# Order of the VectorE stages in the pipelined join between the two attention blocks

A Trainium2 kernel in raw Bass, reviewed for correctness before it was run.

## The reference

~~~python
import numpy as np
import jax
import jax.numpy as jnp
def _softmax(x, axis=-1):
    return jax.nn.softmax(x, axis=axis)
def _gelu(x):
    return jax.nn.gelu(x, approximate=True)
def _silu(x):
    return jax.nn.silu(x)
def _sigmoid(x):
    return jax.nn.sigmoid(x)
def _layernorm(x, axis=-1, eps=1e-05):
    m = jnp.mean(x, axis=axis, keepdims=True)
    v = jnp.var(x, axis=axis, keepdims=True)
    return (x - m) / jnp.sqrt(v + eps)
def _scatter_add(tgt, idx, src, axis=0):
    return tgt.at[idx].add(src)
def _segment_sum(src, seg, n):
    return jax.ops.segment_sum(src, seg, n)
kernel_name = 'mk_sandwich_d1_jaxref_r8_a1e629'
def setup_inputs(seed: int=0):
    np.random.seed(seed)
    _w = jnp.asarray
    def _L0_attn_setup():
        import jax, jax.numpy as jnp
        import numpy as np
        D_MODEL = 256
        N_HEADS = 16
        D_HEAD = D_MODEL // N_HEADS
        key = jax.random.key(seed)
        ks = jax.random.split(key, 5)
        s = 0.02
        return {'x': jax.random.normal(ks[0], (4, 256, D_MODEL), dtype=jnp.float32), 'Wq': jax.random.normal(ks[1], (D_MODEL, D_MODEL), dtype=jnp.float32) * s, 'Wk': jax.random.normal(ks[2], (D_MODEL, D_MODEL), dtype=jnp.float32) * s, 'Wv': jax.random.normal(ks[3], (D_MODEL, D_MODEL), dtype=jnp.float32) * s, 'Wo': jax.random.normal(ks[4], (D_MODEL, D_MODEL), dtype=jnp.float32) * s}
    _L0_attn_in = _L0_attn_setup()
    def _L0_ffn_setup():
        import jax, jax.numpy as jnp
        import numpy as np
        H = 256
        NH = 32
        KVH = 4
        HD = 128
        E = 32
        TOPK = 8
        I = 128
        EPS = 1e-05
        THETA = 10000.0
        def _rmsnorm(x, w, eps=EPS):
            xf = x.astype(jnp.float32)
            var = jnp.mean(xf * xf, axis=-1, keepdims=True)
            return (w * (xf * jax.lax.rsqrt(var + eps))).astype(x.dtype)
        def _rope(x, pos):
            d = x.shape[-1]
            inv_freq = 1.0 / THETA ** (jnp.arange(0, d, 2, dtype=jnp.float32) / d)
            ang = pos.astype(jnp.float32)[:, None] * inv_freq[None, :]
            cos = jnp.cos(ang)[None, :, None, :]
            sin = jnp.sin(ang)[None, :, None, :]
            x1, x2 = jnp.split(x, 2, axis=-1)
            return jnp.concatenate([x1 * cos - x2 * sin, x1 * sin + x2 * cos], axis=-1)
        key = jax.random.key(seed)
        ks = jax.random.split(key, 16)
        s = 0.02
        n = lambda k, shape: jax.random.normal(k, shape, dtype=jnp.float32) * s
        return {'hidden_states': jax.random.normal(ks[0], (1, 64, H), dtype=jnp.float32), 'ln1_w': jnp.ones((H,), jnp.float32), 'ln2_w': jnp.ones((H,), jnp.float32), 'Wq': n(ks[1], (H, NH * HD)), 'Wk': n(ks[2], (H, KVH * HD)), 'Wv': n(ks[3], (H, KVH * HD)), 'Wo': n(ks[4], (NH * HD, H)), 'Wr': n(ks[5], (H, E)), 'expert_bias': jax.random.normal(ks[6], (E,), dtype=jnp.float32) * 0.1, 'Wg': n(ks[7], (E, H, I)), 'Wu': n(ks[8], (E, H, I)), 'Wd': n(ks[9], (E, I, H)), 'Wsg': n(ks[10], (H, I)), 'Wsu': n(ks[11], (H, I)), 'Wsd': n(ks[12], (I, H))}
    _L0_ffn_in = _L0_ffn_setup()
    _d = {'L0_attn_x': _L0_attn_in['x'], 'L0_attn_Wq': _L0_attn_in['Wq'], 'L0_attn_Wk': _L0_attn_in['Wk'], 'L0_attn_Wv': _L0_attn_in['Wv'], 'L0_attn_Wo': _L0_attn_in['Wo'], 'L0_ffn_ln1_w': _L0_ffn_in['ln1_w'], 'L0_ffn_ln2_w': _L0_ffn_in['ln2_w'], 'L0_ffn_Wq': _L0_ffn_in['Wq'], 'L0_ffn_Wk': _L0_ffn_in['Wk'], 'L0_ffn_Wv': _L0_ffn_in['Wv'], 'L0_ffn_Wo': _L0_ffn_in['Wo'], 'L0_ffn_Wr': _L0_ffn_in['Wr'], 'L0_ffn_expert_bias': _L0_ffn_in['expert_bias'], 'L0_ffn_Wg': _L0_ffn_in['Wg'], 'L0_ffn_Wu': _L0_ffn_in['Wu'], 'L0_ffn_Wd': _L0_ffn_in['Wd'], 'L0_ffn_Wsg': _L0_ffn_in['Wsg'], 'L0_ffn_Wsu': _L0_ffn_in['Wsu'], 'L0_ffn_Wsd': _L0_ffn_in['Wsd']}
    _x0 = _d['L0_attn_x']
    _d['L0_attn_x'] = jax.random.normal(jax.random.fold_in(jax.random.key(seed), 1), (4, 256, 256), dtype=_x0.dtype)
    del _x0
    return _d
def reference(L0_attn_x, L0_attn_Wq, L0_attn_Wk, L0_attn_Wv, L0_attn_Wo, L0_ffn_ln1_w, L0_ffn_ln2_w, L0_ffn_Wq, L0_ffn_Wk, L0_ffn_Wv, L0_ffn_Wo, L0_ffn_Wr, L0_ffn_expert_bias, L0_ffn_Wg, L0_ffn_Wu, L0_ffn_Wd, L0_ffn_Wsg, L0_ffn_Wsu, L0_ffn_Wsd):
    def _L0_attn_ref(x, Wq, Wk, Wv, Wo):
        import jax, jax.numpy as jnp
        import numpy as np
        D_MODEL = 256
        N_HEADS = 16
        D_HEAD = D_MODEL // N_HEADS
        B, T, D = x.shape
        H, Dh = (N_HEADS, D_HEAD)
        q = (x @ Wq.T).reshape(B, T, H, Dh).transpose(0, 2, 1, 3)
        k = (x @ Wk.T).reshape(B, T, H, Dh).transpose(0, 2, 1, 3)
        v = (x @ Wv.T).reshape(B, T, H, Dh).transpose(0, 2, 1, 3)
        scale = Dh ** (-0.5)
        scores = jnp.einsum('bhqd,bhkd->bhqk', q, k) * scale
        causal = jnp.tril(jnp.ones((T, T), dtype=bool))
        scores = jnp.where(causal, scores, -jnp.inf)
        attn = jax.nn.softmax(scores, axis=-1)
        out = jnp.einsum('bhqk,bhkd->bhqd', attn, v)
        out = out.transpose(0, 2, 1, 3).reshape(B, T, D)
        return out @ Wo.T
    def _L0_ffn_ref(hidden_states, ln1_w, ln2_w, Wq, Wk, Wv, Wo, Wr, expert_bias, Wg, Wu, Wd, Wsg, Wsu, Wsd):
        import jax, jax.numpy as jnp
        import numpy as np
        H = 256
        NH = 32
        KVH = 4
        HD = 128
        E = 32
        TOPK = 8
        I = 128
        EPS = 1e-05
        THETA = 10000.0
        def _rmsnorm(x, w, eps=EPS):
            xf = x.astype(jnp.float32)
            var = jnp.mean(xf * xf, axis=-1, keepdims=True)
            return (w * (xf * jax.lax.rsqrt(var + eps))).astype(x.dtype)
        def _rope(x, pos):
            d = x.shape[-1]
            inv_freq = 1.0 / THETA ** (jnp.arange(0, d, 2, dtype=jnp.float32) / d)
            ang = pos.astype(jnp.float32)[:, None] * inv_freq[None, :]
            cos = jnp.cos(ang)[None, :, None, :]
            sin = jnp.sin(ang)[None, :, None, :]
            x1, x2 = jnp.split(x, 2, axis=-1)
            return jnp.concatenate([x1 * cos - x2 * sin, x1 * sin + x2 * cos], axis=-1)
        B, S, _ = hidden_states.shape
        resid = hidden_states
        h = _rmsnorm(hidden_states, ln1_w)
        pos = jnp.arange(S)
        q = (h @ Wq).reshape(B, S, NH, HD)
        k = (h @ Wk).reshape(B, S, KVH, HD)
        v = (h @ Wv).reshape(B, S, KVH, HD)
        q = _rope(q, pos)
        k = _rope(k, pos)
        rep = NH // KVH
        k = jnp.repeat(k, rep, axis=2)
        v = jnp.repeat(v, rep, axis=2)
        scores = jnp.einsum('bqhd,bkhd->bhqk', q, k) / jnp.sqrt(jnp.float32(HD))
        causal = jnp.tril(jnp.ones((S, S), dtype=bool))
        scores = jnp.where(causal[None, None], scores, jnp.float32(-1000000000.0))
        attn = jax.nn.softmax(scores, axis=-1)
        o = jnp.einsum('bhqk,bkhd->bqhd', attn, v).reshape(B, S, NH * HD) @ Wo
        x = resid + o
        resid = x
        h = _rmsnorm(x, ln2_w)
        t = h.reshape(-1, H)
        T = t.shape[0]
        router_scores = jax.nn.sigmoid(t @ Wr)
        _, idx = jax.lax.top_k(router_scores + expert_bias[None, :], TOPK)
        w = jnp.take_along_axis(router_scores, idx, axis=1)
        w = w / jnp.sum(w, axis=-1, keepdims=True)
        wfull = jnp.zeros((T, E), jnp.float32).at[jnp.arange(T)[:, None], idx].set(w)
        g = jnp.einsum('th,ehi->tei', t, Wg)
        u = jnp.einsum('th,ehi->tei', t, Wu)
        act = jax.nn.silu(g) * u
        moe = jnp.einsum('tei,te,eih->th', act, wfull, Wd)
        shared = jax.nn.silu(t @ Wsg) * (t @ Wsu) @ Wsd
        return resid + (moe + shared).reshape(B, S, H)
    x = L0_attn_x
    x = x + _layernorm(_L0_attn_ref(_layernorm(x, axis=-1), L0_attn_Wq, L0_attn_Wk, L0_attn_Wv, L0_attn_Wo), axis=-1)
    x = x + _layernorm(_L0_ffn_ref(_layernorm(x, axis=-1), L0_ffn_ln1_w, L0_ffn_ln2_w, L0_ffn_Wq, L0_ffn_Wk, L0_ffn_Wv, L0_ffn_Wo, L0_ffn_Wr, L0_ffn_expert_bias, L0_ffn_Wg, L0_ffn_Wu, L0_ffn_Wd, L0_ffn_Wsg, L0_ffn_Wsu, L0_ffn_Wsd), axis=-1)
    return x
_drawn_inputs = setup_inputs
def setup_inputs(seed=0):
    import zlib
    import numpy as np
    out = dict(_drawn_inputs(seed))
    spreads = {'L0_ffn_ln1_w': (1.0, 0.6), 'L0_ffn_ln2_w': (1.0, 0.6)}
    factors = {'L0_ffn_Wq': 8.0,
     'L0_ffn_Wk': 8.0,
     'L0_ffn_Wr': 8.0,
     'L0_ffn_expert_bias': 8.0,
     'L0_ffn_Wg': 8.0,
     'L0_ffn_Wu': 8.0,
     'L0_ffn_Wd': 8.0,
     'L0_ffn_Wsg': 8.0,
     'L0_ffn_Wsu': 8.0,
     'L0_ffn_Wsd': 8.0}
    for name, (base, spread) in spreads.items():
        noise = np.random.default_rng([zlib.crc32(name.encode()), seed]).standard_normal(out[name].shape)
        drawn = base * np.exp(spread * noise) if base else spread * noise
        out[name] = jnp.asarray(drawn.astype(out[name].dtype))
    for name, factor in factors.items():
        out[name] = (out[name] * factor).astype(out[name].dtype)
    return out
~~~

## The kernel before

This version deadlocked:

~~~text
DeadlockException: Deadlock detected!
simulate(): machine quiescent with 45 timeline(s) still parked — deadlock:
  core 0 I-2838: parked on SemWait { wait: SyncWait { sync_type: semaphore, id: 194, ant_name: Some("b_h_lo_done"), wait_mode: sem_ge_imm, wait_value: Some(4), wait_reg: None }, receive_overhead_ns: 0 }
  core 0 I-2915: parked on SemWait { wait: SyncWait { sync_type: semaphore, id: 190, ant_name: Some("b_ln_f_ready"), wait_mode: sem_ge_imm, wait_value: Some(2), wait_reg: None }, receive_overhead_ns: 35 }
  core 0 I-2916: parked on DeviceAcquire { device: Engine { engine: Pool, component: WAIT_STAGE }, role: OTHER, parts: DeviceParts { mask: 65535, mode: 0 } }
  core 0 I-2918: parked on DeviceAcquire { device: Engine { engine: Pool, component: WAIT_STAGE }, role: OTHER, parts: DeviceParts { mask: 65535, mode: 0 } }
  core 0 I-2920: parked on DeviceAcquire { device: Engine { engine: Pool, component: WAIT_STAGE }, role: OTHER, parts: DeviceParts { mask: 65535, mode: 0 } }
  core 0 I-2921: parked on DeviceAcquire { device: Engine { engine: Pool, component: WAIT_STAGE }, role: OTHER, parts: DeviceParts { mask: 65535, mode: 0 } }
  core 0 I-2923: parked on DeviceAcquire { device: Engine { engine: Pool, component: WAIT_STAGE }, role: OTHER, parts: DeviceParts { mask: 65535, mode: 0 } }
  core 0 I-2924: parked on DeviceAcquire { device: Engine { engine: Pool, component: WAIT_STAGE }, role: OTHER, parts: DeviceParts { mask: 65535, mode: 0 } }
[cut]
~~~

Parts that the change does not touch are left out, as marked.

~~~python
from contextlib import ExitStack
import numpy as np
import concourse.bass as bass
from concourse import mybir
F32 = mybir.dt.float32
F32R = mybir.dt.float32r
BF16 = mybir.dt.bfloat16
ALU = mybir.AluOpType
ACT = mybir.ActivationFunctionType
AX = mybir.AxisListType.X
PART = 128
NB, SEQ, D = 4, 256, 256
NC = D // PART
NTT = SEQ // PART
NT = NB * NTT
SLOT = 2 * NC * SEQ
EPS = 1e-5
NEG = -1e30
HPI, PAIRS = 8, 4
PCOLS = PART + SEQ
A_HEADS, A_DH = 16, 16
A_ITS = NB * A_HEADS // HPI
A_QKV = 3 * HPI * A_DH
STACK = 64
KV, DH = 4, 128
B_ITS = NB * KV
B_QKV = HPI * DH + 2 * DH
B_WQ = NC * B_QKV
B_WO = HPI * D
B_W = B_WQ + B_WO
WQUART = B_W // 4
NE, TOPK, FF = 32, 8, 128
EW = 2 * NC * FF + D
# ... lines 34 to 41 left out
class Machine:
# ... lines 43 to 46 left out
    def sb(self, name, shape, dt=F32, ctx=None):
        return (ctx or self.ctx).enter_context(self.nc.sbuf_tensor(self.tag + name, shape, dt))
    def sem(self, name, ctx=None):
        return (ctx or self.ctx).enter_context(self.nc.semaphore(self.tag + name))
class Norm:
    LN = (0,)
    RMS = (2,)
    LN_AND_RMS = (0, 1)
    def __init__(self, m, ctx, name, kinds=LN):
        self.m, self.kinds = m, kinds
        K = len(kinds)
# ... lines 58 to 95 left out
    def roots(self, act, b):
        den = self.den[:, :, NTT * b:NTT * (b + 1)]
        act.wait_ge(self.var_ready, b + 1)
        self.m.nc.scalar.activation(den, den, ACT.Sqrt).then_inc(self.root_ready, 1)
    def factors(self, dve, b):
        nc = self.m.nc
        lo, hi = NTT * b, NTT * (b + 1)
# ... lines 103 to 163 left out
def prepare(m, dram):
    nc = m.nc
    m.tag = "pre_"
    with ExitStack() as ctx:
        w_nat = m.sb("w_nat", [PART, 4, NC, D], ctx=ctx)
        norm = Norm(m, ctx, "ln_x")
        turn = Turn(m, ctx, "x", m.rows, m.act_t)
        sem = lambda name: m.sem(name, ctx=ctx)
        x_loaded = [sem(f"x_loaded{t}") for t in range(NT)]
# ... lines 173 to 224 left out
        def _(pe):
            pipeline(((0, lambda i: pe_weights(pe, i)), (1, lambda b: turn.tensor(pe, b))))
        def w_views(i, part):
            src = w_bank(i)
# ... lines 229 to 236 left out
        def act_rows(act, b):
            for t in range(NTT * b, NTT * (b + 1)):
                last = norm.apply(act, m.rows[:, t, :], m.x[:, t, :], t)
            last.then_inc(turn.rows_ready, 1)
        @block.scalar
        def _(act):
# ... lines 243 to 245 left out
            pipeline(((0, lambda b: norm.roots(act, b)), (0, lambda i: act_weights(act, i)),
                      (1, lambda b: turn.scalar(act, b)), (0, lambda b: act_rows(act, b))))
        def dve_weights(dve, i):
            dve.wait_ge(w_hi, i + 1)
# ... lines 250 to 257 left out
        def _(dve):
            arrived = lambda t: dve.wait_ge(x_loaded[t], 16)
            pipeline(((0, lambda b: norm.moments(dve, b, lambda t: m.x[:, t, :], arrived)),
                      (1, lambda b: turn.vector(dve, b)), (0, lambda b: norm.factors(dve, b)),
                      (0, lambda i: dve_weights(dve, i))))
class Attention:
    DRAIN = 5
    ITS = UNITS = 0
    UNROLL = 1
    LATE_NEXT = False
    QUERIES_LATE = None
    POOL_NORMALISES = False
# ... lines 270 to 307 left out
    COPIED = 3
# ... lines 309 to 339 left out
    def stage(self, it, p, lag):
        P = PAIRS * it + p - lag
# ... lines 342 to 495 left out
class AttentionA(Attention):
    ITS, UNITS = A_ITS, 4
    LATE_NEXT = True
    UNROLL = 2
    POOL_NORMALISES = True
# ... lines 501 to 736 left out
W_DMAS = 4
# ... lines 738 to 747 left out
class AttentionB(Attention):
    ITS, UNITS = B_ITS, 7
    KV0, KV1, Q00, Q01, KT, Q10, Q11 = range(7)
    schedule = ((KV0, KV1), (Q00, Q01), (KT,), (Q10, Q11))
    Q_OF = {Q00: (0, 0), Q01: (0, 1), Q10: (1, 0), Q11: (1, 1)}
    KV_OF = {KV0: 0, KV1: 1}
    ROT = {KV0: 0, KV1: 1, Q00: 2, Q01: 3, Q10: 4, Q11: 5}
    NROT = len(ROT)
# ... lines 756 to 778 left out
    BEHIND_STEP = {3: (KV0, KV1), 4: (Q00, Q01), 5: (KT, Q10, Q11)}
# ... lines 780 to 869 left out
        wait(dve, self.o_hi, P + 1)
        self.m.nc.vector.tensor_tensor(self.ot[:, p % 2, 1, :], self.m.o_ps[:],
                                       self.ot[:, p % 2, 0, :].bitcast(F32),
                                       ALU.subtract).then_inc(self.o_ready, 1)
    def act_values(self, act, it):
        wait(act, self.v_raw, NTT * (it + 1))
        wait(act, self.pv_done, PAIRS * it)
        self.m.nc.scalar.activation(self.v[:, 0, :, :].rearrange("p t n -> p (t n)"),
                                    self.values(it, 0, NTT), ACT.Copy).then_inc(self.v_hi, 1)
    def values(self, it, t, n):
        return self.v_row[:, bass.ds((it % 2) * (NTT * DH) + t * DH, n * DH)]
    def dve_values(self, dve, it):
        wait(dve, self.v_hi, it + 1)
        self.m.nc.vector.tensor_tensor(self.v[:, 1, :, :].rearrange("p t n -> p (t n)"),
                                       self.values(it, 0, NTT),
                                       self.v[:, 0, :, :].rearrange("p t n -> p (t n)").bitcast(F32),
                                       ALU.subtract).then_inc(self.v_ready, 1)
    def act_queries(self, act, it, p, P):
        wait(act, self.qt_full, P + 1)
        wait(act, self.s_full, 2 * P - 2)
        self.m.nc.scalar.activation(self.qt[:, p % 2, 0, :], self.m.qt_ps[:],
                                    ACT.Copy).then_inc(self.qt_hi, 1)
    def dve_queries(self, dve, it, p, P):
        wait(dve, self.qt_hi, P + 1)
        self.m.nc.vector.tensor_tensor(self.qt[:, p % 2, 1, :], self.m.qt_ps[:],
                                       self.qt[:, p % 2, 0, :].bitcast(F32),
                                       ALU.subtract).then_inc(self.qt_ready, 1)
    def act_unit(self, act, it, u):
        nc, m = self.m.nc, self.m
        wait(act, self.unit_full, self.UNITS * it + u + 1)
        if u == self.KT:
            wait(act, self.s_full, 2 * PAIRS * (it - 1))
            nc.scalar.activation(self.keys(it, 0, SEQ), m.pj_ps[:, 0:SEQ],
                                 ACT.Copy).then_inc(self.kt_hi, 1)
            return
        r = self.NROT * it + self.ROT[u]
        wait(act, self.rotated, r - 1)
        n = 4 * DH if u in self.Q_OF else DH
        if u in self.KV_OF:
            wait(act, self.v_ready, it - 1)
            nc.scalar.activation(self.values(it, self.KV_OF[u], 1), m.pj_ps[:, DH:2 * DH],
                                 ACT.Copy).then_inc(self.v_raw, 1)
        nc.scalar.activation(self.raw[:, self.ROT[u] % 2, 0:n], m.pj_ps[:, 0:n],
                             ACT.Copy).then_inc(self.raw_ready, 1)
        act.wait_ge(self.raw_ready, r + 1)
        act.sem_inc(self.unit_free, 1)
    def dve_unit(self, dve, it, u):
        nc, m = self.m.nc, self.m
        if u == self.KT:
            wait(dve, self.kt_hi, it + 1)
            nc.vector.tensor_tensor(self.keys(it, 1, SEQ), m.pj_ps[:, 0:SEQ],
                                    self.keys(it, 0, SEQ).bitcast(F32),
                                    ALU.subtract).then_inc(self.kt_ready, 1)
            wait(dve, self.kt_ready, it + 1)
            dve.sem_inc(self.unit_free, 1)
            return
        r = self.NROT * it + self.ROT[u]
        wait(dve, self.raw_ready, r + 1)
        wait(dve, self.rotated, r - 1)
        out, x, factor = self.rotation(u, self.cos_part, 0)
        nc.vector.tensor_tensor(out, x, factor, ALU.mult).then_inc(self.cos_ready, 1)
    def rotation(self, u, product, kind):
        par = self.ROT[u] % 2
        if u in self.Q_OF:
            (_, t), heads, table = self.Q_OF[u], 4, 0
        else:
            t, heads, table = self.KV_OF[u], 1, 2
        halves = lambda x: x[:, par, 0:heads * DH].rearrange("p (h a d) -> p h a d", h=heads, a=2)
        factor = self.m.rope[:, table + kind, t, :].rearrange("p (a d) -> p a d", a=2)
        factor = factor.unsqueeze(1).to_broadcast([PART, heads, 2, DH // 2])
        x = halves(self.raw)
        return halves(product), x[:, :, ::-1, :] if kind else x, factor
    def pool_unit(self, pool, it, u):
        if u == self.KT:
            return
        nc = self.m.nc
        r = self.NROT * it + self.ROT[u]
        par = self.ROT[u] % 2
        wait(pool, self.raw_ready, r + 1)
        wait(pool, self.rotated, r - 1)
        out, x, factor = self.rotation(u, self.sin_part, 1)
        nc.gpsimd.tensor_tensor(out, x, factor, ALU.mult).then_inc(self.sin_ready, 1)
        wait(pool, self.cos_ready, r + 1)
        wait(pool, self.sin_ready, r + 1)
        if u in self.Q_OF:
            half, t = self.Q_OF[u]
            wait(pool, self.qt_full, PAIRS * (it - 1) + 2 * half + 2)
            out, n = self.q_row[:, half, t, :], 4 * DH
        else:
            t = self.KV_OF[u]
            wait(pool, self.unit_full, self.UNITS * (it - 1) + self.KT + 1)
            out, n = self.k_row[:, t, :], DH
        nc.gpsimd.tensor_tensor(out, self.cos_part[:, par, 0:n], self.sin_part[:, par, 0:n],
                                ALU.add).then_inc(self.rotated, 1)
    def quarter(self, it, part=None):
        q = (it % NB) * WQUART
        if part is None:
            return self.w_raw[:, bass.ds(q, WQUART)]
        group = it // NB + 1
        return self.w[:, bass.ds((group % 2) * (2 * B_W) + q + part * B_W, WQUART)]
    def act_weights(self, act, it):
        if not self.more_weights(it):
            return
        wait(act, self.w_loaded, 16 * W_DMAS * (it // NB + 1))
        wait(act, self.w_done, PAIRS * (it - 2))
        self.m.nc.scalar.activation(self.quarter(it, 0), self.quarter(it), ACT.Copy).then_inc(self.w_hi, 1)
    def slot_pool(self, pool, it, p, units=True):
        if not self.stage(it, p, 0):
            return
        if units:
            for u in self.schedule[p]:
                self.pool_unit(pool, it + 1, u)
        if p == PAIRS - 2 and self.more_weights(it):
            wait(pool, self.w_hi, it + 1)
            self.m.nc.gpsimd.tensor_tensor(self.quarter(it, 1), self.quarter(it),
                                           self.quarter(it, 0).bitcast(F32),
                                           ALU.subtract).then_inc(self.w_ready, 1)
    def more_weights(self, it):
        return it < B_ITS - NB if isinstance(it, int) else self.splitting
    def build(self, dram):
        nc, m = self.m.nc, self.m
        middles = ((2, self.ITS - NB), (self.ITS - NB, self.ITS - 1))
        block = self.ctx.enter_context(nc.Block())
        @block.sync
        def _(sp):
            def load_weights(g):
                wait(sp, self.w_ready, 4 * g)
                for dst, src in group_weights(m, dram, g):
                    sp.dma_start(dst, src).then_inc(self.w_loaded, 16)
            def load_batch(it, b):
                if not (isinstance(it, int) and it == self.COPIED):
                    sp.wait_ge(self.unit_full, self.UNITS * it)
                sp.dma_start(self.src_t[:].bitcast(F32), m.act_t[:, b * SLOT:(b + 1) * SLOT].bitcast(F32),
                             ).then_inc(self.src_loaded, 16)
            load_weights(1)
            sp.wait_ge(self.join.turn.lo_done, NB)
            load_batch(3, 3)
            with sp.Fori(1, KV - 1) as g:
                load_batch(NB * g, 0)
                load_batch(NB * g + 1, 1)
                load_weights(g + 1)
                load_batch(NB * g + 2, 2)
                load_batch(NB * g + 3, 3)
            for b in range(NB):
                load_batch(NB * (KV - 1) + b, b)
            sp.wait_ge(self.src_loaded, 16 * (self.ITS - self.COPIED))
        @block.gpsimd
        def _(pool):
            pool.sem_inc(self.w_ready, 4)
            pipeline(self.join.gpsimd(pool))
            for u in range(self.UNITS):
                self.pool_unit(pool, 0, u)
            self.run(pool, self.slot_pool, middles)
        def behind(eng, unit):
            def work(s):
                for u in self.BEHIND_STEP.get(s, ()):
                    unit(eng, 0, u)
            return work
        @block.tensor
        def _(pe):
            turn = self.join.turn
            turn.tensor(pe, 0)
            turn.tensor(pe, 1)
            pe.wait_ge(turn.lo_done, 1)
            for s in (3, 4, 5):
                for u in self.BEHIND_STEP[s]:
                    self.pe_unit(pe, 0, u)
                if s < 5:
                    turn.tensor(pe, s - 1)
            self.pe_queries_t(pe, 0, 0, 0)
            pe.wait_ge(turn.lo_done, NB)
            self.run(pe, self.slot_pe, middles)
        @block.scalar
        def _(act):
            pipeline(self.join.scalar(act), behind(act, self.act_unit))
            self.act_queries(act, 0, 0, 0)
            self.run(act, self.slot_act, middles)
        @block.vector
        def _(dve):
            pipeline(self.join.vector(dve), behind(dve, self.dve_unit))
            self.dve_queries(dve, 0, 0, 0)
            dve.wait_ge(self.join.f_ready, NB)
            self.run(dve, self.slot_dve, middles)
class Join:
    def __init__(self, m, ctx, rows):
        self.m, self.rows = m, rows
        self.norm_a = Norm(m, ctx, "ln_a")
        self.norm_f = Norm(m, ctx, "ln_f", Norm.LN_AND_RMS)
        self.turn = Turn(m, ctx, "h", rows, m.act_t, weight=m.lnw[:, 0, :])
        self.acc = m.acc[:].rearrange("p (t d) -> p t d", t=NT)
        self.attn_ready = m.sem("attn_ready", ctx=ctx)
        self.x1_ready = m.sem("x1_ready", ctx=ctx)
        self.f_ready = m.sem("f_ready", ctx=ctx)
    def vector(self, dve):
        x, acc, norm_a, norm_f = self.m.x, self.acc, self.norm_a, self.norm_f
        def arrived(t):
            dve.wait_ge(self.x1_ready, t // NTT + 1)
        return ((0, lambda b: norm_a.moments(dve, b, lambda t: acc[:, t, :])),
                (1, lambda b: norm_f.moments(dve, b, lambda t: x[:, t, :], arrived)),
                (0, lambda b: norm_a.factors(dve, b)),
                (2, lambda b: self.turn.vector(dve, b)),
                (1, lambda b: norm_f.factors(dve, b)))
    def scalar(self, act):
        def attention(b):
            for t in range(NTT * b, NTT * (b + 1)):
                last = self.norm_a.apply(act, self.rows[:, t, :], self.acc[:, t, :], t)
            last.then_inc(self.attn_ready, 1)
        def ffn_input(b):
            for t in range(NTT * b, NTT * (b + 1)):
                last = self.norm_f.apply(act, self.rows[:, t, :], self.m.x[:, t, :], t, 1)
            last.then_inc(self.turn.rows_ready, 1)
        return ((0, lambda b: self.norm_a.roots(act, b)), (1, lambda b: self.norm_f.roots(act, b)),
                (0, attention), (1, ffn_input), (2, lambda b: self.turn.scalar(act, b)))
    def gpsimd(self, pool):
        m, nc, norm = self.m, self.m.nc, self.norm_f
        def add(b):
            pool.wait_ge(self.attn_ready, b + 1)
            rows = slice(NTT * b, NTT * (b + 1))
            nc.gpsimd.tensor_tensor(m.x[:, rows, :], m.x[:, rows, :], self.rows[:, rows, :],
                                    ALU.add).then_inc(self.x1_ready, 1)
        def residual(b):
            pool.wait_ge(norm.ready, b + 1)
            for t in range(NTT * b, NTT * (b + 1)):
                last = nc.gpsimd.tensor_scalar(self.acc[:, t, :], m.x[:, t, :],
                                               norm.factor[:, 0, t:t + 1], norm.shift[:, 0, t:t + 1],
                                               ALU.mult, ALU.add)
            last.then_inc(self.f_ready, 1)
        return ((0, add), (1, residual))
def experts(m, dram):
    nc = m.nc
    m.tag = "moe_"
    half = NT * PART // 2
    steps = 2 * (NE + 1)
    with ExitStack() as ctx:
        sb = lambda name, shape, dt=F32: m.sb(name, shape, dt, ctx=ctx)
        sem = lambda name: m.sem(name, ctx=ctx)
        wr_raw = sb("wr_raw", [PART, NC, NE])
        wr = sb("wr", [PART, 2, NC, NE], F32R)
        bias = sb("bias", [PART, NE])
        score = sb("score", [PART, NT, NE])
        biased = sb("biased", [PART, NT, NE])
        best = sb("best", [PART, NT, TOPK])
        struck = sb("struck", [PART, NT, NE])
        gate = sb("gate", [PART, NT, NE])
        gsum = sb("gsum", [PART, NT])
        gate_t = sb("gate_t", [NE, NT * PART])
        w_raw = [sb(f"w_raw{i}", [PART, EW]) for i in range(2)]
        w = [sb(f"w{i}", [PART, 2, EW], F32R) for i in range(2)]
        share = [sb(f"share{i}", [PART, NT * PART]) for i in range(2)]
        silu = [sb(f"silu{i}", [PART, half]) for i in range(2)]
        scaled = [sb(f"scaled{i}", [PART, half]) for i in range(2)]
        hidden = [sb(f"hidden{i}", [PART, half]) for i in range(2)]
        hid = [sb(f"hid{i}", [PART, 2, half], F32R) for i in range(2)]
        norm = Norm(m, ctx, "rms", Norm.RMS)
        turn = Turn(m, ctx, "h", m.rows, m.act_t, first_bank=4, weight=m.lnw[:, 1, :])
        final = Norm(m, ctx, "ln_o")
        wr_loaded, wr_hi, wr_ready = sem("wr_loaded"), sem("wr_hi"), sem("wr_ready")
        routed, sigmoid_done, route = sem("routed"), sem("sigmoid_done"), sem("route")
        gates_ready = sem("gates_ready")
        gate_turned, gate_copied, gate_out = sem("gate_turned"), sem("gate_copied"), sem("gate_out")
        w_loaded = [sem(f"w_loaded{i}") for i in range(2)]
        share_loaded = [sem(f"share_loaded{i}") for i in range(2)]
        ones_ready = sem("ones_ready")
        up_hi, up_ready = sem("up_hi"), sem("up_ready")
        dn_hi, dn_ready = sem("dn_hi"), sem("dn_ready")
        gu_full = sem("gu_full")
        silu_done = sem("silu_done")
        scaled_done = sem("scaled_done")
        hidden_done = sem("hidden_done")
        hid_hi = sem("hid_hi")
        hid_ready = sem("hid_ready")
        down_done = sem("down_done")
        ended = sem("ended")
        ln_done = sem("ln_done")
        added, last_added = sem("added"), sem("last_added")
        out_done = sem("out_done")
        acc = m.acc[:].rearrange("p (t d) -> p t d", t=NT)
        gu = [[m.banks[:, 2 * i + j, :] for j in range(2)] for i in range(2)]
        sums = m.banks[:, 4:8, :].rearrange("p k (a d) -> p (k a) d", a=2)
        act_b = m.act_t[:].rearrange("p (b n) -> p b n", b=NB)
        UP = 2 * NC * FF
        def tokens(part, c, t):
            at = part * NC * SEQ + c * SEQ + (t % NTT) * PART
            return act_b[:, t // NTT, at:at + PART]
        def half_tokens(part, c, n):
            at = part * NC * SEQ + c * SEQ
            return act_b[:, NB // 2 * n:NB // 2 * (n + 1), at:at + SEQ]
        def loads(e, par):
            raw = w_raw[par][:]
            gu_view = raw[:, 0:UP].rearrange("p (j c i) -> p j c i", j=2, c=NC)
            if isinstance(e, int) and e == 0:
                src = [dram[n].rearrange("(c p) i -> p c i", p=PART) for n in ("wsg", "wsu")]
                down = dram["wsd"]
            else:
                src = [dram[n][bass.ds(e - 1, 1), :, :].rearrange("e (c p) i -> p (e c) i", p=PART)
                       for n in ("wg", "wu")]
                down = dram["wd"][bass.ds(e - 1, 1), :, :].rearrange("e p d -> p (e d)")
            return [(gu_view[:, 0, :, :], src[0]), (gu_view[:, 1, :, :], src[1]), (raw[:, UP:EW], down)]
        block = ctx.enter_context(nc.Block())
        @block.sync
        def _(sp):
            def load(e, par):
                wait(sp, dn_ready, e - 1)
                for dst, src in loads(e, par):
                    sp.dma_start(dst, src).then_inc(w_loaded[par], 16)
            def load_share(e, par):
                wait(sp, scaled_done, 2 * (e - 1))
                row = dram["gates"][bass.ds(e - 1, 1), :].to_broadcast([PART, NT * PART])
                sp.dma_start(share[par][:], row).then_inc(share_loaded[par], 16)
            load(0, 0)
            load(1, 1)
            sp.wait_ge(gate_copied, 1)
            sp.dma_start(dram["gates"], gate_t[:]).then_inc(gate_out, 16)
            sp.wait_ge(gate_out, 16)
            load_share(1, 1)
            load(2, 0)
            with sp.Fori(0, NE // 2 - 1) as j:
                for k in range(2):
                    load_share(2 * j + 2 + k, k)
                    load(2 * j + 3 + k, 1 - k)
            load_share(NE, 0)
            sp.wait_ge(share_loaded[0], 16 * (NE // 2))
            for b in range(NB):
                if b < NB - 1:
                    sp.wait_ge(added, b + 1)
                else:
                    sp.wait_ge(last_added, 1)
                sp.dma_start(dram["out"].rearrange("b (t p) d -> b p t d", p=PART)[b],
                             m.rows[:, NTT * b:NTT * (b + 1), :]).then_inc(out_done, 16)
            sp.wait_ge(out_done, 16 * NB)
        def pe_up(pe, e, n, par):
            H = 2 * e + n
            if n == 0:
                wait(pe, up_ready, e + 1)
            wait(pe, hidden_done, H - 1)
            for j in range(2):
                for c in range(NC):
                    at = (j * NC + c) * FF
                    last = three(nc, gu[n][j], w[par][:, 0, at:at + FF], w[par][:, 1, at:at + FF],
                                 half_tokens(0, c, n), half_tokens(1, c, n), c == 0, c == NC - 1)
            last.then_inc(gu_full, 1)
        def pe_down(pe, e, n, par, first=False, end=False):
            H = 2 * e + n
            wait(pe, dn_ready, e + 1)
            wait(pe, hid_ready, H + 1)
            for t in range(NT // 2):
                last = three(nc, sums[:, n * (NT // 2) + t, :],
                             hid[n][:, 0, t * PART:(t + 1) * PART], hid[n][:, 1, t * PART:(t + 1) * PART],
                             w[par][:, 0, UP:EW], w[par][:, 1, UP:EW],
                             first and t % 2 == 0, end and t % 2 == 1, skip=True)
            last.then_inc(down_done, 1)
        @block.tensor
        def _(pe):
            def router(b):
                if b == 0:
                    pe.wait_ge(wr_ready, 1)
                pe.wait_ge(turn.lo_done, b + 1)
                for t in range(NTT * b, NTT * (b + 1)):
                    for c in range(NC):
                        last = three(nc, gu[1][1][:, t * NE:(t + 1) * NE], tokens(0, c, t),
                                     tokens(1, c, t), wr[:, 0, c, :], wr[:, 1, c, :],
                                     c == 0, c == NC - 1)
                last.then_inc(routed, 1)
            pipeline(((0, lambda b: turn.tensor(pe, b)), (1, router)))
            pe_up(pe, 0, 0, 0)
            pe.wait_ge(sigmoid_done, 1)
            pe_up(pe, 0, 1, 0)
            pe.wait_ge(gates_ready, 1)
            for t in range(NT):
                last = nc.tensor.transpose(m.banks[0:NE, 4 + t // 4, (t % 4) * PART:(t % 4 + 1) * PART],
                                           gate[:, t, :], m.ident[:])
            last.then_inc(gate_turned, 1)
            for n in range(2):
                pe_up(pe, 1, n, 1)
                pe.wait_ge(gate_copied, 1)
                pe_down(pe, 0, n, 0, first=True)
            with pe.Fori(0, NE // 2 - 1) as j:
                for k in range(2):
                    for n in range(2):
                        pe_up(pe, 2 * j + 2 + k, n, k)
                        pe_down(pe, 2 * j + 1 + k, n, 1 - k)
            for n in range(2):
                pe_up(pe, NE, n, 0)
                pe_down(pe, NE - 1, n, 1)
            for n in range(2):
                pe_down(pe, NE, n, 0, end=True)
        def act_split_up(act, e, par, k):
            wait(act, w_loaded[par], 16 * 3 * (k + 1))
            wait(act, gu_full, 2 * (e - 1))
            nc.scalar.activation(w[par][:, 0, 0:UP], w_raw[par][:, 0:UP], ACT.Copy).then_inc(up_hi, 1)
        def act_split_down(act, e, par):
            wait(act, down_done, 2 * (e - 1))
            nc.scalar.activation(w[par][:, 0, UP:EW], w_raw[par][:, UP:EW], ACT.Copy).then_inc(dn_hi, 1)
        def act_silu(act, e, n):
            H = 2 * e + n
            wait(act, gu_full, H + 1)
            wait(act, scaled_done, H - 1)
            nc.scalar.activation(silu[n][:], gu[n][0], ACT.Silu).then_inc(silu_done, 1)
        def act_hidden(act, e, n):
            H = 2 * e + n
            wait(act, hidden_done, H + 1)
            wait(act, down_done, H - 1)
# ... lines 1272 to 1281 left out
        def _(act):
# ... lines 1283 to 1288 left out
            def rows(b):
                for t in range(NTT * b, NTT * (b + 1)):
                    last = norm.apply(act, m.rows[:, t, :], acc[:, t, :], t)
                last.then_inc(turn.rows_ready, 1)
            pipeline(((0, lambda b: b and norm.roots(act, b)), (1, lambda b: turn.scalar(act, b)),
                      (0, rows)))
            act_split_up(act, 0, 0, 0)
# ... lines 1296 to 1327 left out
        def pool_scale(pool, e, n, par):
            H = 2 * e + n
# ... lines 1330 to 1359 left out
        def dve_hidden(dve, e, n):
            H = 2 * e + n
# ... lines 1362 to 1364 left out
        def dve_split(dve, e, n):
            H = 2 * e + n
# ... lines 1367 to 1401 left out
        def _(dve):
# ... lines 1403 to 1406 left out
            pipeline(((0, lambda b: b and norm.moments(dve, b, lambda t: acc[:, t, :])),
                      (1, lambda b: turn.vector(dve, b)), (0, lambda b: norm.factors(dve, b))))
            dve_route(dve)
            dve_hidden(dve, 0, 0)
# ... lines 1411 to 1420 left out
            def arrived(t):
                dve.wait_ge(ended, t // NTT + 1)
            pipeline(((0, total), (1, lambda b: final.factors(dve, b)),
                      (0, lambda b: final.moments(dve, b, lambda t: acc[:, t, :], arrived))))
            dve.wait_ge(ln_done, NB)
# ... lines 1426 to 1428 left out
def program(nc, dram):
    with ExitStack() as ctx:
        m = Machine(nc, ctx)
        m.banks = ctx.enter_context(nc.psum_tensor("banks", [PART, 8, 512], F32))
# ... lines 1433 to 1461 left out
_NAMES = {
# ... lines 1463 to 1475 left out
def kernel(**inputs):
# ... lines 1477 to 1480 left out
    for name, source in _NAMES.items():
        a = np.ascontiguousarray(inputs[source])
        arrays["in_" + name] = a
        dram[name] = nc.dram_tensor("in_" + name, a.shape, F32, kind="ExternalInput").ap()
    arrays["rope"] = rope_tables()
    dram["rope"] = nc.dram_tensor("rope", arrays["rope"].shape, F32, kind="ExternalInput").ap()
    dram["gates"] = nc.dram_tensor("gates", (NE, NT * PART), F32, kind="Internal").ap()
    dram["out"] = nc.dram_tensor("out", (NB, SEQ, D), F32, kind="ExternalOutput").ap()
# ... lines 1489 to 1492 left out
~~~

## The change

The join normalises the first attention's output, adds it to `x`, normalises again for the second block, and transposes the result into `act_t`. It runs as a pipeline over four batches on VectorE, ScalarE, Pool and TensorE. The change places the factors of the second norm ahead of the low-half split of the transposed rows in each VectorE step. VectorE then walks the stages in the same order as ScalarE, which applies the norm before it copies the high half.

~~~diff
--- before.py
+++ after.py
@@ -1066,10 +1066,10 @@
             dve.wait_ge(self.x1_ready, t // NTT + 1)
         return ((0, lambda b: norm_a.moments(dve, b, lambda t: acc[:, t, :])),
                 (1, lambda b: norm_f.moments(dve, b, lambda t: x[:, t, :], arrived)),
                 (0, lambda b: norm_a.factors(dve, b)),
-                (2, lambda b: self.turn.vector(dve, b)),
-                (1, lambda b: norm_f.factors(dve, b)))
+                (1, lambda b: norm_f.factors(dve, b)),
+                (2, lambda b: self.turn.vector(dve, b)))
     def scalar(self, act):
         def attention(b):
             for t in range(NTT * b, NTT * (b + 1)):
                 last = self.norm_a.apply(act, self.rows[:, t, :], self.acc[:, t, :], t)
~~~

## The check

The check is the build for the chip, then a run in the instruction-level simulator with its race detector on. The run must end, and the outputs must be finite and agree with the reference within bounds. The ways it can end:

A. it passes
B. a data race: two accesses to the same memory (SBUF, PSUM or DRAM) that nothing orders, a PSUM bank conflict among them
C. a semaphore race: a wait that different increments can meet, or an increment or clear that is not ordered with a wait and can change what the wait sees
D. deadlock or hang: instructions wait on each other for ever, whether the build finds the cycle, the simulator stops, or the run times out
E. NaN or inf turns up in an output or on the way
F. wrong values: finite, but they differ from the reference by more than the check allows
G. a read of memory that was never written or still holds another tile's data, or an access out of bounds
H. the build refuses the kernel: no space, an operand or instruction that the hardware rules do not allow, or a check of the builder such as low-precision accumulation
I. the chip stops the program with an error

## The review, before the run

`pipeline` and `Turn` are not shown. From their use, step s runs each stage on batch s minus its lag, in tuple order, and the `behind` work follows at the end of the step. There are six steps.

**Cycle in the old order.** In step 2, ScalarE runs `norm_a.roots(2)`, `norm_f.roots(1)`, `attention(2)`, `ffn_input(1)`, `turn.scalar(0)`. VectorE ran `turn.vector(0)` before `norm_f.factors(1)`. The low half needs the high half from `turn.scalar(0)`, which sits behind `ffn_input(1)`, which needs `norm_f.factors(1)`. The report agrees: Pool is parked on `b_ln_f_ready >= 2`, which is `residual(1)`, and `b_h_lo_done >= 4` fits the SP wait.

**New order, step s.**
- `norm_a.factors(s)` needs `norm_a.roots(s)`, which is first on ScalarE.
- `norm_f.moments(s-1)` needs `x1_ready` at s, so `add(s-1)`, so `attention(s-1)` of the previous ScalarE step.
- `norm_f.factors(s-1)` needs `norm_f.roots(s-1)`, which needs only moments already issued.
- `ffn_input(s-1)` then proceeds, `turn.scalar(s-2)` follows, and `turn.vector(s-2)` is last. No backward edge remains.

**Pool.** `add(s)` precedes `residual(s-1)`. `add(3)` waits behind `residual(1)` from step 2, which needs `norm_f.ready` 2 from VectorE step 2. `residual(3)` needs count 4 from VectorE step 4. Both are reached.

**TensorE with the early units.** Its order is T0, T1, `lo_done >= 1`, KV0, KV1, T2, Q00, Q01, T3, KT, Q10, Q11.
- `lo_done` 1 comes in VectorE step 2. T2 needs `rows_ready` 3 from ScalarE step 3, and T3 needs 4 from step 4.
- If `Turn` held only one bank, T1, T2 and T3 would need `lo_done` 1, 2 and 3, from steps 2, 3 and 4. That order also works.
- KV0 and KV1 have r = 0 and 1, so `wait(act, self.rotated, r - 1)` asks nothing of Pool.
- Q00 has r = 2 and needs one rotation. Pool starts rotating after `residual(3)`, whose factor is issued in VectorE step 4 ahead of that step's units. This closes only if `behind` follows the stages. If it ran first, ScalarE would wait for `rotated` before `norm_f.roots(3)`, and the kernel would hang.
- KT frees `pj_ps` through VectorE after `kt_ready`; Q10 and Q11 need `rotated` 3 and 4 on ScalarE. Pool supplies both.

**Buffers.** `add` reads `rows` after `attn_ready`, and `ffn_input` overwrites them only after the chain `x1_ready`, moments, roots, factors. `residual` overwrites `acc` after `norm.ready`; its readers in `norm_a` are ordered before it through `attn_ready`. `dve.wait_ge(self.join.f_ready, NB)` guards later accumulation into `acc`. `raw`, `cos_part` and `sin_part` have two slots, and `rotated >= r-1` covers the use at r-2.

**`act_t` and `src_t`.** The first units read batch 0 after `lo_done` 1. The SP copy and the main TensorE run wait for `lo_done` at `NB`. Loads are 1 + 8 + 4 = 13, matching `self.ITS - self.COPIED` with 16 iterations.

**Weights.** `pool.sem_inc(self.w_ready, 4)` releases `load_weights(1)`; each group adds four more increments.

**Semaphores.** `unit_free` is raised by ScalarE or VectorE, but each unit is issued after the previous release, so the increments are ordered. The swap changes no increment count.

**PSUM.** `pj_ps` is written before `lo_done` reaches `NB`, so it must lie outside the transpose banks still in use. The explicit wait before `self.run` suggests that only banks written later, the score banks among them, overlap them. The layout is not shown.

**Numerics.** The swapped stages exchange no data, and the values computed are the same.

The place that deserves the least trust is the early units running beside the transposes: the bank layout, and the position of `behind` within a step. This region was beyond the old stop and had not run to its end.

A 0.76, B 0.07, C 0.02, D 0.09, E 0.01, F 0.03, G 0.01, H 0.01, I 0.00

Forecast: A

## The result

The version passed the check.

## Why

The two runs decide the main question. They differ only in the place of two entries in the tuple that `Join.vector` returns. The first deadlocked and the second passed, so the order of those two stages was the fault and the move removed it.

**Old cycle, in code order.** This assumes that `pipeline` walks the tuple once per step with batch s minus the lag.
- On VectorE in step 2, `turn.vector(0)` stood before `norm_f.factors(1)`.
- On ScalarE in step 2, `ffn_input(1)` stands before `turn.scalar(0)`.
- `turn.vector(0)` waited for the high half from `turn.scalar(0)`. That stood behind `ffn_input(1)`, which waited for `norm_f.factors(1)`, which stood behind `turn.vector(0)`.

Step 2 is the first step with a turn stage, so `norm_f.factors(0)` had already run in step 1. This fits the report: `b_ln_f_ready` is awaited at 2, the value `residual(1)` asks for, and it never arrives.

**New order.** `norm_f.factors(s-1)` waits, as far as its use shows, for `norm_f.roots(s-1)`, which stands before `attention` and `ffn_input` on ScalarE. `ffn_input(s-1)` can then end, `turn.scalar(s-2)` follows, and `turn.vector(s-2)` is last on VectorE. In the printed order no cycle is left between the two engines.

**The lag on `norm_f.moments`.** It stands ahead of `norm_a.factors` in the tuple. With lag 1 it waits for `x1_ready` of the batch before, which `add` raises after the previous step's `attention`. With lag 0, `norm_f.moments(0)` would wait for `add(0)`. `add(0)` needs `attention(0)`, which needs `norm_a.factors(0)`, later on VectorE: a new deadlock (not run).

**Early units.** Q00 has r = 2, so `wait(act, self.rotated, r - 1)` asks for one rotation. Pool rotates only after `residual(3)`, whose factor comes in VectorE step 4 from ScalarE's `norm_f.roots(3)` of step 4. The `behind` work must therefore come after that step's `norm_f` stages. If it came first, ScalarE would wait at Q00 with the root still behind it (not run). The pass means that this does not happen.

**Buffers.**
- `add` reads `rows` after `attn_ready`. `ffn_input` overwrites the same rows only after `x1_ready`, the moments, the roots and the factors.
- `residual` overwrites `acc` after `pool.wait_ge(norm.ready, b + 1)`, and the earlier reads of `acc` precede `attn_ready`.
- `dve.wait_ge(self.join.f_ready, NB)` holds VectorE's main run until Pool has written `acc`.
- The reload of `src_t` waits at `sp.wait_ge(self.join.turn.lo_done, NB)`, which all four batches now reach.

**Values.** The two stages exchange no data, so the arithmetic is the same in either order. The first run ended before any comparison, so the second is the only evidence shown for the values.

**Not settled.** The bodies of `pipeline`, `Turn` and `Norm.apply` are left out, so the link from `turn.vector` to `turn.scalar` is inferred from use. Only eight of the 45 parked timelines are printed. Which PSUM banks the early units and the transposes share is not visible; the pass shows no conflict reported there.

## On a chip

The pass leaves open whether the chip's activation results keep the same experts among the top eight, because the Trainium skill, in "ScalarE: Activation LUTs", says that functions are piecewise cubic fits with measured errors such as 58 ULP for `Sqrt`, and a near tie in the router could fall the other way. Whether the simulator models those fits is not shown, and no chip run is shown.

## The review in hindsight

The forecast was right. The deciding step was the walk through "New order, step s", which tied the waiting VectorE stages to ScalarE or Pool stages that do not wait behind them and found "No backward edge remains." The review also explained the old report by number: `b_ln_f_ready` at 2 is `residual(1)`.

It then followed the region that the old run had never finished, down to Q00's single rotation, and stated the condition on which that closes: the place of `behind` within a step. The code printed could not close it, and the pass did.

One comparison would have added support. In `prepare` and `experts`, VectorE runs `turn.vector` before `factors`, but ScalarE there also runs `turn.scalar` before it writes the rows, so the two engines agree. In `Join`, ScalarE has `ffn_input` before `turn.scalar`, so the old VectorE order disagreed with it.

The statement that each unit is issued after the previous `unit_free` release rests on code left out; the pass does not contradict it.

## What to carry to other kernels

When several engines walk the same software pipeline, write out one full step for each engine, with batch numbers, and look for a stage that waits on something which, on the other engine, is queued behind the consumer of a stage that comes later on its own engine. Start with the first step in which every lag is active: here steps 0 and 1 ran and step 2 locked. Before an order is copied from a sibling pipeline, check it against the partner engine's order too. After a deadlock fix, trace the code beyond the old stop as well, since the stopped run did not reach its end.
